# A change to a kernel

A Trainium2 kernel in raw Bass. Each change is traced through the code before it is run; then its result is given, and at the end why.

## The inputs

The reference program's inputs, by name, type and shape:

~~~text
x: float32 [8, 256, 256]
ctx_2048: float32 [8, 77, 512]
mask_BxS2_ik0: int32 [8, 77]
mask_BxS2_if0: int32 [8, 77]
L0_xattn_b: float32 [1]
L0_ffn_gate_w: float32 [256, 8]
L0_ffn_Wg: float32 [8, 256, 704]
L0_ffn_Wu: float32 [8, 256, 704]
L0_ffn_Wd: float32 [8, 704, 256]
L0_ffn_Sg: float32 [256, 352]
L0_ffn_Su: float32 [256, 352]
L0_ffn_Sd: float32 [352, 256]
L1_xattn_W_in: float32 [256, 256]
L1_xattn_b_in: float32 [256]
L1_xattn_g_res: float32 [256]
L1_xattn_g_init: float32 [512]
L1_ffn_gate_w: float32 [32, 256]
L1_ffn_e_bias: float32 [32]
L1_ffn_up_w: float32 [32, 128, 256]
L1_ffn_down_w: float32 [32, 256, 128]
L1_ffn_shared_up_w: float32 [512, 256]
L1_ffn_shared_down_w: float32 [256, 512]
~~~

## The kernel

This version passes the check below. Parts that the changes do not touch are left out, as marked.

~~~python
from contextlib import ExitStack
import numpy as np
import concourse.bass as bass
from concourse import mybir
F32 = mybir.dt.float32
BF16 = mybir.dt.bfloat16
I32 = mybir.dt.int32
U32 = mybir.dt.uint32
ALU = mybir.AluOpType
ACT = mybir.ActivationFunctionType
AX = mybir.AxisListType
P = 128
B, S, D = 8, 256, 256
NT = B * S // P
# ... lines 15 to 20 stand in the diff
E1 = 32
NBLK = NT * 2 + E0 - 1
WE = 4 * I0 + 6 * D
WSH = 4 * IS0 + 3 * D
SC = 4
TOPK = 6
RW = 300
RW0, TRASH0 = D + 4, NBLK * P + P
RK, RC, RT6 = D, D + 8, D + 40
NB1 = (B * S * TOPK + E1 * (P - 1)) // P
TRASH = P * P + P
LOW = -3.0e38
EARLY = 12
LATE = NT - EARLY
EPS = 1e-5
RSQ_MAGIC = 1597463007.0
RSQ_SCALE = 64.0 / 9.0
CHAIN = 9
CI = 0
CL = CI + P
CT = CL + 77
CT2 = CT + 77
CIO = CT2 + 512
CTC = CIO + NBLK
CJ = CTC + 2
CTR = CJ + 1
CIM = CTR + P
CLO = CIM + 16
CT6 = CLO + 64
CT0 = CT6 + NT
NC_ = CT0 + NT
def shape_constants():
    c = np.zeros((P, NC_ + RW), np.float32)
    c[:, CI:CI + P] = np.eye(P, dtype=np.float32)
    eps = np.float32(0.001)
    dt = -np.log(-np.expm1(-eps), dtype=np.float32)
    a = np.exp(-dt, dtype=np.float32)
    b = np.exp(-eps, dtype=np.float32)
    j = np.arange(KV)
    gap = j[None, :] - j[:, None]
    low = np.where(gap >= 0, np.float64(a) ** np.maximum(gap, 0), 0.0) * np.float64(b)
    c[:KV, CL:CL + KV] = np.where(low < 1e-37, 0.0, low)
    c[:KV, CT:CT + KV] = gap >= 0
    t = np.arange(S)
    for k in range(2):
        c[:, CT2 + k * S:CT2 + (k + 1) * S] = (np.arange(P)[:, None] + k * P) <= t[None, :]
        c[:, CTC + k] = np.arange(P) + k * P
    c[:, CIO:CIO + NBLK] = np.arange(NBLK)
    c[:, CJ] = np.arange(P)
    c[:, CTR:CTR + P] = np.arange(P)[:, None] < np.arange(P)[None, :]
    c[:, CIM:CIM + 16] = np.arange(16) * P
    e = np.arange(8)
    c[:, CLO:CLO + 64] = (e[None, :] < e[:, None]).reshape(-1)
    c[:, CT0:CT0 + NT] = (np.arange(NT)[None, :] * P + np.arange(P)[:, None]) * 2 + TRASH0
    c[:, CT6:CT6 + NT] = (np.arange(NT)[None, :] * P + np.arange(P)[:, None]) * TOPK + TRASH
    return c
class Queue:
    def __init__(self, sem):
        self.sem, self.count, self.items, self.met = sem, 0, [], {}
    def __call__(self, fn, *after, sig=True):
        for w in after:
            if w is None:
                continue
            sem, value = w
            if self.met.get(sem.name, 0) < value:
                self.met[sem.name] = value
                self.items.append((None, sem, value))
        self.items.append((fn, self.sem if sig else None, 1))
        if sig:
            self.count += 1
        return (self.sem, self.count)
    def wait(self, w):
        sem, value = w
        if self.met.get(sem.name, 0) < value:
            self.met[sem.name] = value
            self.items.append((None, sem, value))
    def dma(self, fn, sem, value, *after):
        self(fn, *after, sig=False)
        self.items[-1] = (fn, sem, 16)
        return (sem, value)
    def begin(self, n):
        self.number, self.outer, self.parts, self.ends = n, self.items, [], []
        self.at = self.count, dict(self.met)
    def part(self, skipped=0):
        self.count, self.met, self.items = self.at[0], dict(self.at[1]), []
        if skipped:
            self.wait((self.sem, self.count))
            self.items.append((lambda e: e.nop(), self.sem, skipped))
            self.count += skipped
    def keep(self, limit):
        self.parts.append((limit, self.items))
        self.ends.append((self.count, self.met))
    def join(self):
        self.items = self.outer + [(self.number, None, self.parts)]
        self.met = {k: min(m.get(k, 0) for c, m in self.ends) for k in self.ends[0][1]}
    def run(self, eng, items):
        for fn, sem, value in items:
            if isinstance(value, list):
                self.choose(eng, fn(), value)
            elif fn is None:
                eng.wait_ge(sem, value)
            else:
                ins = fn(eng)
                if sem is not None:
                    ins.then_inc(sem, value)
    def choose(self, eng, n, parts):
        limit, items = parts[0]
        if len(parts) == 1:
            self.run(eng, items)
            return
        with eng.If(n <= limit):
            self.run(eng, items)
        with eng.Else():
            self.choose(eng, n, parts[1:])
    def issue(self, eng):
        self.run(eng, self.items)
def build(nc, x, ctxt, mask, plT, b0, gate0, w0, w0s, winT, b_in, g_res, g_init, gate1, e_bias, w1, consts, out):
    xd = x.rearrange("b (s p) d -> p (b s) d", p=P)
    od = out.rearrange("b (s p) d -> p (b s) d", p=P)
    DX = nc.dram_tensor("sorted_x", (NBLK * P, RW0), F32).ap()
    DY = nc.dram_tensor("sorted_y", (TRASH0 + B * S * 2, D), F32).ap()
    DS = nc.dram_tensor("patches", (2, KV + 1, B * D), F32).ap()
    DX1 = nc.dram_tensor("rows_in", (P * P + 1, RW), F32).ap()
    DY1 = nc.dram_tensor("rows_out", (TRASH + B * S * TOPK, D), F32).ap()
    with ExitStack() as st:
        def alloc(st, name, shape, dt=F32):
            return st.enter_context(nc.sbuf_tensor(name, shape, dt))
        def sb(name, shape, dt=F32):
            return alloc(st, name, shape, dt)
        def sem(name):
            return st.enter_context(nc.semaphore(name))
        pe, act, dve, pool, sp = (Queue(sem("s_" + n)) for n in ("pe", "act", "dve", "pool", "sp"))
        X = sb("X", [P, NT, D])
        CC = sb("CC", [P, NC_])
        IDB = sb("IDB", [P, P], BF16)
        TRB = sb("TRB", [P, P], BF16)
        ONB = sb("ONB", [P, P], BF16)
        EB = sb("EB", [P, 32])
        B0 = sb("B0", [P, 1])
        G0 = sb("G0", [P, 2, 8])
        G1 = sb("G1", [P, 2, 32])
        GR = sb("GR", [P, 2])
        BNS = sb("BNS", [P, 4, 6])
        MV = sb("MV", [P, NT, 2])
        VE = sb("VE", [P, NT])
        RS = sb("RS", [P, NT])
        RT = sb("RT", [P, NT])
        RI = sb("RI", [P, NT], I32)
        RI2 = sb("RI2", [P, NT], I32)
        R2 = sb("R2", [P, NT])
        XT = sb("XT", [P, 2, 2, P])
        XTR = sb("XTR", [P, 2, 2, P])
        M8 = sb("M8", [P, 8])
        RD = sb("RD", [P, 8])
        PR = sb("PR", [P, 2, NT])
        SLOT = sb("SLOT", [P, 2, NT], U32)
        TAB = sb("TAB", [1, NBLK + 1], I32)
        PB = st.enter_context(nc.psum_tensor("PB", [P, 8, 512], F32))
        s_x = [sem(f"s_x{i}") for i in range(NG)]
# ... lines 180 to 186 stand in the diff
        s_y6 = [sem(f"s_y6{i}") for i in range(11)]
        s_xs = [sem(f"s_xs{i}") for i in range(3)]
        s_zero, s_spill, s_out = (sem(n) for n in ("s_zero", "s_spill", "s_out"))
        s_sc = [sem(f"s_sc{i}") for i in range(NG)]
        s_ga = [sem(f"s_ga{i}") for i in range(4)]
        ident = CC[:, CI:CI + P]
        one = ExitStack()
        WS = sb("WS", [P, WSH])
        WK = sb("WK", [P, 5152])
        BIG = alloc(one, "BIG", [P, E0, WE])
        ROOM = BIG[:, 5:8, :].rearrange("p e c -> p (e c)")
        CX = ROOM[0:KV, 0:4096].rearrange("k (b d) -> k b d", b=B)
        A = ROOM[:, 4096:8320]
        DPA = ROOM[0:KV + 1, 8320:10368].rearrange("k (b d) -> k b d", b=B)
        SELA = ROOM[0:KV + 1, 10368:12416]
        MB = ROOM[:, 12416:13032]
        SS = WK[:, 0:2 * NH * KV].rearrange("p (a h k) -> p a h k", a=2, h=NH)
        PT = WK[0:KV, 1232:2256]
        OT = WK[:, 2256:2512].rearrange("p (h d) -> p h d", h=NH)
        KB = WK[:, 2512:3744].rearrange("p (b c h k) -> p b c h k", b=2, c=2, h=4)
        VA = WK[0:KV, 3744:4272].rearrange("k (b h d) -> k b h d", b=2, h=NH)
        XN = WK[:, 4272:4784].rearrange("p (a d) -> p a d", a=2)
        MI = WK[:, 0:B * KV].bitcast(I32)
        XNA = BIG[:, 4, 0:NT * RW0].rearrange("p (t d) -> p t d", t=NT)
        PLT = WK[0:KV, 4784:4792]
        PLI = WK[0:KV, 4792:4800].bitcast(I32)
        GI = WK[0:KV, 4800:5056]
        def load(name, k, dst, src, q=sp, *after):
            return q.dma(lambda e: e.dma_start(dst, src), s_in[name], 16 * k, *after)
        t_x = [sp.dma(lambda e: e.dma_start(X[:, 0:4, :], xd[:, 0:4, :]), s_x[0], 16)] + [None] * (NG - 1)
        t_cc = load("cc", 1, CC[:], consts[:, 0:NC_])
        cxd = ctxt.rearrange("b k d -> k b d")
        t_mask = load("mask", 1, MI, mask.rearrange("b k -> (b k)").partition_broadcast(P), act)
        t_b0 = load("b0", 1, B0[:], b0.partition_broadcast(P))
        t_cx = [load("ctx0", 1, CX[:, 0:2, :], cxd[:, 0:2, :], act), load("ctx1", 1, CX[:, 2:B, :], cxd[:, 2:B, :], act)]
        t_pl = load("pl", 1, PLI, plT, act)
        t_gi = load("gi", 1, GI, g_init[0:D].partition_broadcast(KV), act)
        for g in range(1, NG):
            t_x[g] = sp.dma(lambda e, g=g: e.dma_start(X[:, 4 * g:4 * g + 4, :], xd[:, 4 * g:4 * g + 4, :]), s_x[g], 16)
        load("sm", 1, EB[:], e_bias.partition_broadcast(P))
        load("sm", 2, GR[:], g_res)
        load("sm", 3, G0[:], gate0)
        load("sm", 4, G1[:], gate1)
        t_sm = (s_in["sm"], 64)
        t_bin = load("bin", 1, DPA[KV:KV + 1, :, :], b_in.unsqueeze(0).unsqueeze(0).broadcast_to([1, B, D]))
        t_wsh = load("ws", 1, WS[:], w0s)
        t_w = [sp.dma(lambda e, j=j: e.dma_start(BIG[:, j, :], w0[j]), s_w[j], 16) for j in range(4)]
        def whole(steps):
            while True:
                try:
                    next(steps)
                except StopIteration as end:
                    return end.value
        def rsqrt_steps(v, y, *after):
            n, m = v.shape[-1], v.shape[0]
            ri, ri2, rt = RI[0:m, 0:n], RI2[0:m, 0:n], RT[0:m, 0:n]
            t = dve(lambda e: e.tensor_scalar(ri, v.bitcast(I32), 1, None, ALU.logical_shift_right), *after)
            yield 0
            t = dve(lambda e: e.tensor_scalar(ri2, ri, -1.0, RSQ_MAGIC, ALU.mult, ALU.add), t)
            y0 = ri2.bitcast(F32)
            for fn in (lambda e: e.tensor_tensor(rt, y0, y0, ALU.mult),
                       lambda e: e.tensor_tensor(rt, rt, v, ALU.mult),
                       lambda e: e.scalar_tensor_tensor(rt, rt, -10.0 / 3.0, rt, ALU.add, ALU.mult),
                       lambda e: e.scalar_tensor_tensor(y, rt, 5.0, y0, ALU.add, ALU.mult),
                       lambda e: e.scalar_tensor_tensor(rt, y, -0.5 / RSQ_SCALE, y, ALU.mult, ALU.mult),
                       lambda e: e.tensor_tensor(rt, rt, v, ALU.mult),
                       lambda e: e.scalar_tensor_tensor(y, rt, 1.5, y, ALU.add, ALU.mult)):
                yield 0
                t = dve(fn, t)
            return t
        def rsqrt(v, y, *after):
            return whole(rsqrt_steps(v, y, *after))
        t_idb = dve(lambda e: e.tensor_copy(IDB[:], ident), t_cc)
        t_trb = dve(lambda e: e.tensor_copy(TRB[:], CC[:, CTR:CTR + P]), t_cc)
        t_onb = pool(lambda e: e.memset(ONB[:], 1.0))
        t_kb0 = pool(lambda e: e.memset(WK[:, 2512:3744], 0.0))
        t_va0 = pool(lambda e: e.memset(WK[0:KV, 3744:4272], 1.0))
# ... lines 264 to 290 left out
        def first_norm(g):
            for i in range(4 * g, 4 * g + 4):
                dve(lambda e, i=i: e.bn_stats(BNS[:, i % 4, :], X[:, i, :]), t_x[g], *bn[-4:])
            for i in range(4 * g, 4 * g + 4):
                t = dve(lambda e, i=i: e.bn_aggr(MV[:, i, :], BNS[:, i % 4, :]), (dve.sem, dve.count - 3))
# ... lines 296 to 535 left out
        def routing():
# ... lines 537 to 580 left out
            for i in range(NT):
                for k in range(2):
                    pool.dma(lambda e, i=i, k=k: e.indirect_dma_start(
                        out=DX, out_offset=bass.IndirectOffsetOnAxis(ap=SLOT[:, k, i:i + 1], axis=0),
                        in_=XNA[:, i, :], in_offset=None), s_sc[i // 4],
# ... lines 586 to 635 left out
                R[n]["to"] = dve(lambda e: e.tensor_tensor(DEST[:, i:i + 1], DT[:, i % 4, 0:1], DT[:, i % 4, 1:2],
                                                           ALU.add), t, t1)
        def up(n):
            kind, i = items[n]
            if kind == "b":
                if i == 0:
                    for t in (*t_w, Z["tab"]):
                        pe.wait(t)
# ... lines 644 to 681 left out
        def down(n):
# ... lines 683 to 699 left out
            else:
                R[n]["y"] = dve(lambda e: e.tensor_scalar(YS[:, i % 2, :], PB[:, 7, 0:D], DT[:, i % 4, 2:3], None, ALU.mult),
                                R[n]["dn"], r(n - 2, "ys"), Z["pr"], R[n]["w"])
                R[n]["ys"] = pool.dma(lambda e: e.indirect_dma_start(
                    out=DY, out_offset=bass.IndirectOffsetOnAxis(ap=DEST[:, i:i + 1], axis=0),
                    in_=YS[:, i % 2, :], in_offset=None), s_y2[i % 2], 16 * (i // 2 + 1), R[n]["y"], R[n]["to"])
        s_y2 = [sem(f"s_y{i}") for i in range(2)]
# ... lines 707 to 732 left out
        t_clear = (s_pad, 16 * 32)
# ... lines 734 to 761 left out
        XR = sb("XR", [P, NT, RW])
# ... lines 763 to 800 left out
        H3, BK = {}, {}
        def bank(i):
            return (1, 3)[i % 2] if i < GB[1] else 2 + i % 3
# ... lines 804 to 819 left out
        def combine(g):
            a, b = GB[g], GB[g + 1]
# ... lines 822 to 837 left out
        def attend(g):
            a, b = GB[g], GB[g + 1]
# ... lines 840 to 856 left out
                o, k = PB[:, bank(i), D:2 * D], bank(i)
                for c in range(2):
                    pe(lambda e, c=c: e.matmul(o, XP(i)[:, c, :], WIN[:, c, :], start=(c == 0), stop=False),
                       H3[("x", i)], H3["win"], *BK[k])
                t = pe(lambda e: e.matmul(o, SELT[:, i * P:(i + 1) * P], DP[:, i // 2, :], start=False, stop=True),
                       t_dp)
                H3[("m", i)] = t
                t = dve(lambda e: e.tensor_tensor(X[:, i, :], X[:, i, :], o, ALU.add), t)
                BK[k] = (t,)
                return stats(i, t)
            for p in range(a, b, 2):
                two = range(p, min(p + 2, b))
                for i in two:
                    turn(i)
                yield 1
                for i in two:
                    H3["s"] = mul(i)
                    yield i - p
                load_expert(H3["s"])
        def XP(i):
            return (XTW if i % 4 < 2 else XTR)[:, i % 2, :, :]
        def prep(g):
            a, b = GB[g], GB[g + 1]
            H3[("s", g)] = H3["s"]
            t = dve(lambda e: e.tensor_scalar(VE[:, a:b], MV[:, a:b, 1], RSQ_SCALE, RSQ_SCALE * EPS, ALU.mult, ALU.add), H3["s"])
            t = yield from rsqrt_steps(VE[:, a:b], RS[:, a:b], t)
            t = offset(a, b, t)
            load_expert(t)
            yield 1
            for i in range(a, b):
                scaled(i, t, XR[:, i, 0:D])
                yield 0
            yield 1
            def turn(i):
                k, t = turned(i, XR[:, i, 0:D])
                H3[("xt", i)] = act(lambda e: e.activation(XTA[:, :, i * P:(i + 1) * P],
                                                           PB[:, k, 0:D].rearrange("p (c t) -> p c t", c=2), ACT.Copy), t)
                BK[k] = (H3[("xt", i)],)
            def rout(i):
                k = bank(i)
                for c in range(2):
                    t = pe(lambda e, c=c: e.matmul(PB[:, k, 256:288], XTA[:, c, i * P:(i + 1) * P], G1[:, c, :],
                                                   start=(c == 0), stop=(c == 1)), H3[("xt", i)], t_sm, *BK[k])
                H3[("r", g)] = act(lambda e: e.activation(SC_[:, g % 2, i - a, :], PB[:, k, 256:288], ACT.Sigmoid), t,
                                   H3.get(("comb", g - 2)))
                BK[k] = (H3[("r", g)],)
            for step_ in (turn, rout):
                for p in range(a, b, 2):
                    for i in range(p, min(p + 2, b)):
                        step_(i)
                    yield 1
        at_ = [0]
        def room(n, w):
            a = at_[0]
            at_[0] += n * w
            return SCW[:, a:a + n * w].rearrange("p (t e) -> p t e", t=n)
        scb, rep = room(4, 40), room(4, 40)
        mx, sm2 = room(4, 16), room(4, 16)
        gs, gr = room(4, 12), room(4, 12)
        ga, gb = room(4, 8), room(4, 8)
        m8r = room(4, 8)
        smb = room(4, 16).rearrange("p t e -> p (t e)").bitcast(BF16).rearrange("p (t e) -> p t e", t=4)
        cmb, tt = room(4, 32), room(4, 32)
        over = WK[:, 2208:2336].rearrange("p (t e) -> p t e", t=4)
        wide = WK[:, 2048:2176].rearrange("p (e m) -> p e m", e=E1)
        den = room(1, 4).rearrange("p a t -> p (a t)")
        def route_init():
            dve(lambda e: e.memset(SCAN, 0.0))
            for v in (CUR, FREE, EV):
                t = dve(lambda e, v=v: e.memset(v, 0.0))
            t = dve(lambda e: e.memset(EV[:, 0:1], 1.0), t)
            for k in range(4):
                t = dve(lambda e, k=k: e.tensor_scalar(POS[:, 32 * k:32 * k + 32], CC[:, CIO:CIO + 32], float(P),
                                                       float(32 * k * P + 1), ALU.mult, ALU.add), t_cc)
            t = dve(lambda e: e.tensor_scalar(POS, POS, CC[:, CJ:CJ + 1], None, ALU.add), t)
            t = dve(lambda e: e.memset(XR[:, :, RT6:RW], 0.0))
            t = dve(lambda e: e.tensor_copy(XR[:, :, RT6], CC[:, CT6:CT6 + NT]), t)
            H3["ones"] = pool(lambda e: e.memset(ONF, 1.0))
# ... lines 935 to 940 stand in the diff
            count = [0]
            def op(fn, *after):
                count[0] += 1
                return dve(fn, *after)
            def pace():
                return int(count[0] % 5 == 0)
            scr = SC_[:, g % 2, 0:n, :]
            scb_, rep_, mx_, sm_, gs_, gr_, ga_, gb_, smb_, cmb_, tt_, over_ = (
                v[:, 0:n, :] for v in (scb, rep, mx, sm2, gs, gr, ga, gb, smb, cmb, tt, over))
            den_ = den[:, 0:n]
            s32 = scb_[:, :, 0:32]
            pair = s32.rearrange("p t (q w) -> p t q w", w=2)
            s4 = s32.rearrange("p t (q f) -> p t q f", f=4)
            mxp = mx_.rearrange("p t (q w) -> p t q w", w=2)
            smp = sm_.rearrange("p t (q w) -> p t q w", w=2)
            t = op(lambda e: e.tensor_tensor(s32, scr, EB[:].unsqueeze(1).broadcast_to([P, n, 32]), ALU.add),
                   H3[("r", g)], t_sm, H3["ri"])
            yield 0
            t1 = op(lambda e: e.tensor_tensor(mx_, pair[:, :, :, 0], pair[:, :, :, 1], ALU.max), t)
            t2 = op(lambda e: e.tensor_tensor(sm_, pair[:, :, :, 0], pair[:, :, :, 1], ALU.add), t)
            yield 0
            t1 = op(lambda e: e.tensor_tensor(ga_, mxp[:, :, :, 0], mxp[:, :, :, 1], ALU.add), t1)
            t2 = op(lambda e: e.tensor_tensor(gb_, smp[:, :, :, 0], smp[:, :, :, 1], ALU.max), t2)
            yield 0
            t = op(lambda e: e.tensor_tensor(gs_[:, :, 0:8], ga_, gb_, ALU.max), t1, t2)
            yield pace()
            def top(src, dst, k, t):
                for i in range(n):
                    t1 = op(lambda e, i=i: e.max(m8r[:, i, :], src[:, i, :]), t)
                yield pace()
                t1 = op(lambda e: e.memset(m8r[:, 0:n, k:8], LOW), t1)
                yield 0
                for i in range(n):
                    t = op(lambda e, i=i: e.match_replace(dst[:, i, :], m8r[:, i, :], src[:, i, :], LOW), t1)
                yield pace()
                return t
            t = yield from top(gs, gr, 4, t)
            t = op(lambda e: e.tensor_tensor(ga_, gs_[:, :, 0:8], gr_[:, :, 0:8], ALU.is_gt), t)
            yield 0
            t = op(lambda e: e.tensor_tensor(s4, s4, bc(ga_, 4), ALU.mult), t)
            yield pace()
            load_expert(t)
            t = yield from top(scb, rep, TOPK, t)
            t = op(lambda e: e.tensor_tensor(smb_, s32, rep_[:, :, 0:32], ALU.is_gt), t)
            H3[("sm", g)] = t
            load_expert(t)
            yield "picked"
            pe(lambda e: e.matmul(PB[:, 5, 0:32 * n], TRB[:], smb_.rearrange("p t e -> p (t e)"), start=True, stop=False,
                                  skip_group_check=True), t, t_trb, t_onb, H3.get("base"))
            for i in range(n):
                t_rk = pe(lambda e, i=i: e.matmul(PB[:, 5, (i + 1) * 32:(n + 1) * 32], ONB[:],
                                                  smb[:, i, :].unsqueeze(1).broadcast_to([P, n - i, 32]), start=False,
                                                  stop=(i == n - 1), skip_group_check=True))
            yield "ranked"
            t = op(lambda e: e.tensor_tensor(cmb_, smb_, scr, ALU.mult), t)
            H3[("comb", g)] = t
            yield 0
            t = op(lambda e: e.tensor_reduce(den_, cmb_, AX.X, ALU.add), t)
            yield 0
            t = op(lambda e: e.tensor_scalar(den_, den_, 1e-20, None, ALU.add), t)
            yield pace()
            t = op(lambda e: e.reciprocal(den_, den_), t)
            yield 0
            t_cb = op(lambda e: e.scalar_tensor_tensor(XR[:, a:b, RC:RC + 32], cmb_, 2.5, bc(den_, 32), ALU.mult,
                                                       ALU.mult), t)
            yield pace()
            loc, tot = PB[:, 5, 0:32 * n].rearrange("p (t e) -> p t e", t=n), PB[:, 5, 32 * n:32 * n + 32]
            n_new, upto = SCAN[:, 0, 16:48], SCAN[:, 1, 16:48]
            def each(v):
                return v.unsqueeze(1).broadcast_to([P, n, 32])
            t = op(lambda e: e.tensor_tensor(OVER, tot, FREE, ALU.subtract), t_rk, H3.get("base"))
            t_ge = op(lambda e: e.tensor_tensor(over_, loc, each(FREE), ALU.is_ge))
            t = op(lambda e: e.tensor_tensor(wide, bc(OVER, 4), CC[:, CIM:CIM + 4].unsqueeze(1).broadcast_to([P, E1, 4]),
                                             ALU.is_gt), t)
            t_lo = op(lambda e: e.tensor_tensor(tt_, loc, each(CUR), ALU.add))
            t_n = t = op(lambda e: e.tensor_reduce(n_new, wide, AX.X, ALU.add), t)
            t_tg = op(lambda e: e.tensor_tensor(T32, tot, FREE, ALU.is_ge))
            for k, (s_, d_) in enumerate(((0, 1), (1, 2), (2, 1), (1, 2), (2, 1))):
                t = op(lambda e, s_=s_, d_=d_, k=k: e.tensor_tensor(
                    SCAN[:, d_, 16:48], SCAN[:, s_, 16:48], SCAN[:, s_, 16 - (1 << k):48 - (1 << k)], ALU.add), t)
                yield 0
            t_up = t
            load_expert(t)
            t = op(lambda e: e.tensor_tensor(NEW, upto, n_new, ALU.subtract), t)
            t_d = op(lambda e: e.tensor_tensor(DELTA, FREE, CUR, ALU.add))
            t = op(lambda e: e.tensor_scalar(NEW, NEW, float(P), EV[:, 0:1], ALU.mult, ALU.add), t)
            t_d = op(lambda e: e.tensor_tensor(DELTA, NEW, DELTA, ALU.subtract), t, t_d)
            yield 0
            t = op(lambda e: e.tensor_tensor(over_, over_, each(DELTA), ALU.mult), t_d, t_ge)
            t = op(lambda e: e.tensor_tensor(tt_, tt_, over_, ALU.add), t, t_lo)
            yield 0
            t = op(lambda e: e.tensor_tensor(tt_, tt_, smb_, ALU.mult), t)
            yield 0
            for i in range(a, b):
                t1 = op(lambda e, i=i: e.max(XR[:, i, RK:RK + 8], tt[:, i - a, :]), t)
            yield 0
            t = op(lambda e: e.tensor_copy(SLOT1[:, a:b, :], XR[:, a:b, RK:RK + 8]), t1)
            for i in range(a, b):
# ... lines 1039 to 1045 stand in the diff
            t1 = op(lambda e: e.tensor_tensor(CUR, CUR, tot, ALU.add))
            t2 = op(lambda e: e.scalar_tensor_tensor(FREE, n_new, float(P), OVER, ALU.mult, ALU.subtract), t_n)
            t = op(lambda e: e.tensor_tensor(CUR, CUR, T32, ALU.add), t, t1)
            yield 0
            t = op(lambda e: e.tensor_scalar(T32, upto, EV[:, 1:2], CC[:, CJ:CJ + 1], ALU.add, ALU.is_le), t, t_up)
            t = op(lambda e: e.tensor_reduce(EV[:, 2:3], T32, AX.X, ALU.add), t)
            t = op(lambda e: e.scalar_tensor_tensor(EV[:, 3:4], EV[:, 2:3], float(E1), EV[:, 2:3], ALU.is_lt, ALU.mult), t)
            t = op(lambda e: e.tensor_tensor(EV[:, 4:5], EV[:, 4:5], EV[:, 3:4], ALU.add), t)
            op(lambda e: e.scalar_tensor_tensor(EV[:, 0:1], upto[:, 31:32], float(P), EV[:, 0:1], ALU.mult, ALU.add))
            H3["base"] = op(lambda e: e.tensor_tensor(EV[:, 1:2], EV[:, 1:2], upto[:, 31:32], ALU.add), t)
            yield 1
        def slot(*gens):
            live = [x for x in gens if x is not None]
            while live:
                for x in list(live):
                    if next(x, 1):
                        live.remove(x)
        for q_ in queues:
            q_.begin(lambda q_=q_: n_of[q_])
        state = list(items), [dict(x_) for x_ in R], list(bn), dict(regs), list(unloaded)
        for n_blocks in BLOCKS:
            items[:] = state[0][:EARLY + n_blocks] + state[0][EARLY + NBLK:]
            R[:] = [dict(x_) for x_ in state[1][:EARLY + n_blocks]] + [dict() for _ in range(LATE)]
            bn[:], unloaded[:] = state[2], state[4]
            LB, N = EARLY + n_blocks - 1, len(items)
            for q_ in queues:
                q_.part((NBLK - n_blocks) * per_block[q_])
            blocks(SPLIT, LB + 2)
            t_ys = [R[LB]["ys"], R[LB - 1]["ys"], R[LB]["y"]]
            for q_ in (act, dve, pool, sp):
                q_.wait(R[LB]["dn"])
            H3.clear()
            BK.clear()
            BK.update({1: (R[LB]["sg"],), 3: (R[LB]["h"],)})
            t_win = load("win", 1, WIN[:], winT, sp)
            for i in range(4):
                gather(i)
            load("dp", 1, R16[0:KV + 1, 0:2048], DS[0], sp)
            load("dp", 2, SELT, DS[1], sp)
            t_dp = (s_in["dp"], 32)
            t_w1s = sp.dma(lambda e: e.dma_start(W1S[:], w1[0:SC].rearrange("c p n -> p c n")), s_w1[4], 16)
            steps = combine(0)
            for n in range(LB + 2, N):
                block_iteration(n)
                if n == LB + 2:
                    down(n - 1)
                    for k in range(2):
                        H3["win"] = dve(lambda e, k=k: e.tensor_scalar(WIN[:, k, :], WIN[:, k, :], GR[:, k:k + 1], None,
                                                                       ALU.mult), t_win, t_sm)
                    route_init()
                elif n < N - 1:
                    slot(steps)
                    down(n - 1)
                    whole(steps)
                    steps = attend(0)
                else:
                    act(lambda e: e.activation(RD[:, 0:1], CC[:, CJ:CJ + 1], ACT.Sigmoid), t_cc, t_att)
                    for k in range(CHAIN):
                        next(steps)
                    down(n - 1)
            block_iteration(N)
            for k in range(GB[1]):
                next(steps)
            down(N - 1)
            last1 = (R[N - 1]["dn"], R[N - 1]["y"])
            for q_ in (act, dve, pool):
                for t in last1:
                    q_.wait(t)
            for q_ in queues:
                q_.keep(n_blocks)
        for q_ in queues:
            q_.join()
        t_ys = ()
        route_pads()
        whole(steps)
        def begin(g, rest):
            a, b = GB[g], GB[g + 1]
            own, ahead = prep(g), None
            for k in range(CHAIN + b - a):
                next(own)
                next(rest, None)
            whole(rest)
            if g + 1 < NR:
                whole(combine(g + 1))
                ahead = attend(g + 1)
                for k in range(CHAIN):
                    next(ahead)
            whole(own)
            if g + 1 < NR:
                for k in range(GB[g + 2] - b + 1):
                    next(ahead)
            return ahead
        ahead = begin(0, iter(()))
        for t in (R[N - 1]["sg"], R[N - 1]["h"], R[N - 1]["hta"], R[N - 1]["xt"], R[N - 1]["y"], *BK[1], *BK[3]):
            pe.wait(t)
        units = [(c, g) for g in range(NR) for c in range(SC)]
        rec = [dict() for _ in units]
        drained = [None] * NR
        group_of = {i: g for g in range(NR) for i in range(GB[g], GB[g + 1])}
        def up1(n):
            c, g = units[n]
            lo, hi = GB[g] * P, GB[g + 1] * P
            b, q, o = n % 2, rec[n], rec[n - 2] if n >= 2 else {}
            for k in range(2):
                q["up"] = pe(lambda e, k=k: e.matmul(PB[:, b, 0:hi - lo], W1S[:, c, k * P:(k + 1) * P],
                                                     XTA[:, k, lo:hi], start=(k == 0), stop=(k == 1)),
                             t_w1s, H3[("xt", GB[g + 1] - 1)], o.get("sg"))
            q["sg"] = act(lambda e: e.activation(SG[:, b, 0:hi - lo], PB[:, b, 0:hi - lo], ACT.Relu), q["up"], o.get("h"))
            q["h"] = act(lambda e: e.activation(HF[:, b, 0:hi - lo], SG[:, b, 0:hi - lo], ACT.Square), q["sg"], o.get("dn"))
        def down1(n):
            c, g = units[n]
            a, m = GB[g], GB[g + 1] - GB[g]
            b, q = n % 2, rec[n]
            for t4 in range(m):
                q["dn"] = pe(lambda e, t4=t4: e.matmul(
                    PB[:, 6 + t4 // 2, (t4 % 2) * D:(t4 % 2 + 1) * D],
                    HF[:, b, t4 * P:(t4 + 1) * P], W1S[:, c, 256:512],
                    start=(c == 0 and t4 % 2 == 0), stop=False, skip_group_check=True),
                    q["h"], drained[g - 1] if g and c == 0 else None)
            if c == SC - 1:
                for t4 in range(m):
                    t = pe(lambda e, t4=t4: e.matmul(PB[:, 6 + t4 // 2, (t4 % 2) * D:(t4 % 2 + 1) * D], ident,
                                                     X[:, a + t4, :], start=False, stop=True, skip_group_check=True),
                           H3[("s", g)])
                drained[g] = act(lambda e: e.activation(
                    X[:, a:a + m, :], PB[:, 6:8, :].rearrange("p a (t d) -> p (a t) d", t=2)[:, 0:m, :], ACT.Copy), t)
        def reach(steps, mark):
            while next(steps) != mark:
                pass
        for g in range(NR):
            u, steps = 3 * g, route(g)
            if ahead is not None:
                next(ahead)
            up1(u)
            reach(steps, "picked")
            if ahead is not None:
                for k in range(2):
                    next(ahead)
            reach(steps, "ranked")
            down1(u)
            reach(steps, "slots")
            if ahead is None:
                whole(steps)
                break
            whole(ahead)
            up1(u + 1)
            up1(u + 2)
            down1(u + 1)
            down1(u + 2)
# ... lines 1195 to 1200 stand in the diff
                down1(n - 1)
            if n == first:
                t = dve(lambda e: e.tensor_scalar(D2, ident, EV[:, 4:5], None, ALU.mult), H3["base"])
                t = pe(lambda e: e.matmul(PB[:, 4, 0:P], ONF, D2, start=True, stop=True), t, H3["ones"], *BK[4])
                t_meta = dve(lambda e: e.tensor_copy(EBK, PB[:, 4, 0:P]), t)
        e4, pack = EBK[0:1, :].rearrange("p (q j) -> p q j", j=4), OVER[0:1, :]
        t = dve(lambda e: e.scalar_tensor_tensor(pack, e4[:, :, 3], float(E1), e4[:, :, 2], ALU.mult, ALU.add), t_meta)
        for j in (1, 0):
            t = dve(lambda e, j=j: e.scalar_tensor_tensor(pack, pack, float(E1), e4[:, :, j], ALU.mult, ALU.add), t)
        t_tabe = dve(lambda e: e.tensor_copy(TABE[:, 0:32], pack), t)
        PAGES = EV[0:1, 5:6].bitcast(I32)
        t_pages = dve(lambda e: e.tensor_copy(PAGES, EV[0:1, 1:2]), H3["base"])
        for q_ in queues:
            read_number(q_, PAGES, t_pages)
        NPR = P // 2
        G = [dict() for _ in range(NPR)]
        MQ, XL_, YT = {}, {}, {}
        packed = {}
        def pr(s, what):
            return G[s].get(what) if 0 <= s < NPR else None
        def fetch1(s):
# ... lines 1222 to 1228 stand in the diff
                for k in range(2):
                    G[s]["T"] = pe(lambda e, j=j, k=k: e.transpose(
                        PB[:, s % 2, (2 * j + k) * P:(2 * j + k + 1) * P], XB[:, (2 * s + j) % 12, k * P:(k + 1) * P],
                        ident), XL_[2 * s + j], pr(s - 2, "xt"), rec[-2 + s % 2]["sg"])
            G[s]["xt"] = act(lambda e: e.activation(XTB[:, s % 3, :, :, :].rearrange("p a k t -> p (a k t)"),
                                                    PB[:, s % 2, :], ACT.Copy), G[s]["T"], pr(s - 3, "U"))
        def meta1(q):
            a, m = 4 * q, q % 2
            xb = XB[:, a % 12:a % 12 + 4, :]
            ready = [XL_[b] for b in range(a, a + 4)]
            t = dve(lambda e: e.tensor_tensor(K8[:, m, :, :], xb[:, :, RK:RK + 8], bc(POS[:, a:a + 4], 8), ALU.is_gt),
                    t_meta, *ready)
            t2 = dve(lambda e: e.tensor_tensor(OH[:, m, :, :], iota(32, 4), bc(EBK[:, a:a + 4], 32), ALU.is_equal))
            t = dve(lambda e: e.tensor_reduce(KK[:, m, :], K8[:, m, :, :], AX.X, ALU.add), t)
            t2 = dve(lambda e: e.tensor_tensor(OH[:, m, :, :], OH[:, m, :, :], xb[:, :, RC:RC + 32], ALU.mult), t2)
            t1 = dve(lambda e: e.tensor_tensor(PT6[:, m, :], xb[:, :, RT6], POS[:, a:a + 4], ALU.max))
            t = dve(lambda e: e.tensor_tensor(DST[:, a:a + 4], PT6[:, m, :], KK[:, m, :], ALU.add), t, t1)
            MQ[q] = dve(lambda e: e.tensor_reduce(WT[:, a:a + 4], OH[:, m, :, :], AX.X, ALU.add), t2)
        def four_experts(queue, q):
            def load_(e):
                packed[queue, q] = e.value_load(TABE[0:1, q:q + 1], min_val=0, max_val=E1 ** 4 - 1)
            queue(load_, t_tabe, *(t_w1e if q == 0 else ()), sig=False)
        def expert(queue, b):
            return (packed[queue, b // 4] >> (5 * (b % 4))) & (E1 - 1)
        def w1e(b, lo, hi):
            return W1E[:, bass.ds(expert(pe, b), 1), lo:hi].rearrange("p e c -> p (e c)")
        def weights2(s):
            for j in range(2):
                G[s]["w", j] = dve(lambda e, j=j: e.tensor_copy(
                    WUP[:, s % 2, j, :], W1E[:, bass.ds(expert(dve, 2 * s + j), 1), 0:256].rearrange("p e c -> p (e c)")),
                    pr(s - 2, "U"))
        def up2(s):
            for j in range(2):
                for k in range(2):
                    G[s]["U"] = pe(lambda e, j=j, k=k: e.matmul(
                        PB[:, 4 + s % 4, j * P:(j + 1) * P], WUP[:, s % 2, j, k * P:(k + 1) * P], XTB[:, s % 3, j, k, :],
                        start=(k == 0), stop=(k == 1)), G[s]["xt"], G[s]["w", j], pr(s - 4, "h"), H3["base"], t_meta,
                        drained[NR - 1] if s % 4 > 1 else None)
        def square2(s):
            u = PB[:, 4 + s % 4, 0:256]
            ht = HT1[:, s % 3, :, :].rearrange("p b c -> p (b c)")
            G[s]["sg"] = act(lambda e: e.activation(ht, u, ACT.Relu), G[s]["U"], pr(s - 3, "D"))
            G[s]["h"] = dve(lambda e: e.tensor_tensor(ht, ht, u, ALU.mult), G[s]["sg"])
        def down2(s):
            for j in range(2):
                b = 2 * s + j
                G[s]["D"] = pe(lambda e, b=b, j=j: e.matmul(PB[:, 2 + s % 2, j * D:(j + 1) * D], HT1[:, s % 3, j, :],
                                                            w1e(b, 256, 512), start=True, stop=True),
                               G[s]["h"], pr(s - 2, "y"), *BK[2], *BK[3])
            for j in range(2):
                b = 2 * s + j
                G[s]["y"] = act(lambda e, b=b, j=j: e.activation(
                    YB[b // 8 % 2][:, b % 8, :], PB[:, 2 + s % 2, j * D:(j + 1) * D], ACT.Copy, scale=WT[:, b:b + 1]),
                    G[s]["D"], YT.get(b - 16), MQ[s // 2], H3[("g", NT - 1)])
            for b in (2 * s, 2 * s + 1):
                YT[b] = pool.dma(lambda e, b=b: e.indirect_dma_start(
                    out=DY1, out_offset=bass.IndirectOffsetOnAxis(ap=DST[:, b:b + 1], axis=0),
                    in_=YB[b // 8 % 2][:, b % 8, :], in_offset=None), s_yb[b % 16], 16 * (b // 16 + 1), G[s]["y"], MQ[s // 2])
        Y6 = ([XTA[:].rearrange("p a t -> p (a t)")[:, 1536 * k:1536 * k + 1536] for k in range(2)]
              + [XR[:].rearrange("p t c -> p (t c)")[:, 1536 * k:1536 * k + 1536] for k in range(3)]
              + [W1E[:].rearrange("p e c -> p (e c)")[:, 1536 * k:1536 * k + 1536] for k in range(6)])
        y6d = DY1[TRASH:TRASH + B * S * TOPK, :].rearrange("(t p k) d -> t p (k d)", p=P, k=TOPK)
        last6, ends = {}, {}
        def place(i):
            return i % 5 if i < 10 else i - 5
        def fetch6(i):
            pages = 6 * GB[group_of[i] + 1] + 31
            last6[("l", i)] = sp.dma(
                lambda e: e.dma_start(Y6[place(i)], y6d[i]), s_y6[place(i)], 16 * (i // 5 + 1 if i < 10 else 1),
                last6.get(i - 5) if i < 10 else G[last_pair[0]]["D"], rec[-1]["up"],
                *([YT[b] for b in range(pages - 15, pages + 1)] if pages < 112 else
                  [YT[2 * last_pair[0] - 14 + k] for k in range(16)]))
        def sum_dve(i):
            y = Y6[place(i)]
            t = dve(lambda e: e.tensor_tensor(y[:, 0:3 * D], y[:, 0:3 * D], y[:, 3 * D:6 * D], ALU.add), last6[("l", i)])
            t = dve(lambda e: e.tensor_tensor(y[:, 0:D], y[:, 0:D], y[:, D:2 * D], ALU.add), t)
            yield
# ... lines 1306 to 1309 left out
        def sum_pe(i):
# ... lines 1311 to 1315 left out
            t = pe(lambda e: e.matmul(o, ident, X[:, i, :], start=False, stop=True), drained[NR - 1])
# ... lines 1317 to 1377 left out
        before = [[dict(x_) for x_ in G]] + [dict(d) for d in shared_state[1:]]
# ... lines 1379 to 1452 left out
~~~

## The check

Each version is built for the chip and then run in the instruction-level simulator with its race detector on. The run must end, and the outputs must be finite and agree with the reference within bounds. A version can fail by a data race, a semaphore race, a deadlock, NaN or inf, wrong values, a read of memory that it has not written, or a refusal by the build. The simulator fills memory that was never written with NaN and refuses most reads of bytes that still belong to an earlier tile.

## Change 1, to the kernel above

~~~diff
--- before.py
+++ after.py
@@ -15,6 +15,7 @@
 NG = NT // 4
 GB = (0, 4, 8, 12, NT)
 NR = len(GB) - 1
+HELD = 16
 KV = 77
 NH, DH = 8, 32
 E0, I0, IS0 = 8, 704, 352
@@ -180,7 +181,9 @@
         s_in = {n: sem("s_in_" + n) for n in ("cc", "b0", "ctx0", "ctx1", "mask", "pl", "sm", "gi", "bin", "win", "ws", "w5", "w4", "dp")}
         s_w = [sem(f"s_w{i}") for i in range(4)]
         s_w1 = [sem(f"s_w1{i}") for i in range(5)]
-        s_row = [sem(f"s_row{i}") for i in range(NR)]
+        s_row = [sem(f"s_row{i}") for i in range(NR + 1)]
+        row_waits = [(s_row[g], 16 * 6 * (GB[g + 1] - GB[g])) for g in range(NR - 1)] + [(s_row[NR - 1], 16 * HELD),
+                     (s_row[NR], 16 * (6 * (NT - GB[NR - 1]) - HELD))]
         s_pad = sem("s_pad")
         s_xb = [sem(f"s_xb{i}") for i in range(6)]
         s_yb = [sem(f"s_yb{i}") for i in range(16)]
@@ -935,6 +938,8 @@
         def route_pads():
             for v in (scb[:, :, 32:40], gs[:, :, 8:12]):
                 H3["ri"] = dve(lambda e, v=v: e.memset(v, LOW))
+        def row_signal(g, k):
+            return (s_row[NR], 16 * (k - HELD + 1)) if g == NR - 1 and k >= HELD else (s_row[g], 16 * (k + 1))
         def route(g):
             a, b = GB[g], GB[g + 1]
             n = b - a
@@ -1039,7 +1044,7 @@
                 for j in range(TOPK):
                     pool.dma(lambda e, i=i, j=j: e.indirect_dma_start(
                         out=DX1, out_offset=bass.IndirectOffsetOnAxis(ap=SLOT1[:, i, j:j + 1], axis=0),
-                        in_=XR[:, i, :], in_offset=None), s_row[g], 16 * (6 * (i - a) + j + 1), t, t_cb, t_clear)
+                        in_=XR[:, i, :], in_offset=None), *row_signal(g, 6 * (i - a) + j), t, t_cb, t_clear)
             load_expert(t)
             yield "slots"
             t = op(lambda e: e.tensor_tensor(T32, T32, DELTA, ALU.mult), t_d, t_tg)
@@ -1195,6 +1200,8 @@
             ahead = begin(g + 1, steps)
         first = 3 * NR - 2
         for n in range(first, len(units) + 1):
+            if n == len(units) - 1:
+                pe.wait(row_waits[NR - 1])
             if n < len(units):
                 up1(n)
             if n > first:
@@ -1222,7 +1229,7 @@
             a = 2 * s % 12
             XL_[2 * s] = XL_[2 * s + 1] = sp.dma(lambda e: e.dma_start(
                 XB[:, a:a + 2, :], DX1[1 + 2 * s * P:1 + (2 * s + 2) * P, :].rearrange("(n p) d -> p n d", p=P)),
-                s_xb[s % 6], 16 * (s // 6 + 1), H3[("m", NT - 1)], *[(s_row[g], 16 * 6 * (GB[g + 1] - GB[g])) for g in range(NR)],
+                s_xb[s % 6], 16 * (s // 6 + 1), H3[("m", NT - 1)], *row_waits,
                 pr(s - 6, "T"), MQ.get((s - 6) // 2))
         def turn1(s):
             for j in range(2):
~~~

### Trace

1. The hunks, in order.
 - `HELD = 16` is a new module constant.
 - `s_row` grows from `NR` to `NR + 1` semaphores, and `row_waits` is a new list of (semaphore, value) pairs.
 - `row_signal(g, k)` is a new helper that picks the semaphore and running count of scatter k of group g.
 - In `route`, the 24 scatters per group into DX1 take their semaphore from `row_signal` in place of `s_row[g]`.
 - In the last unit loop, `pe.wait(row_waits[NR - 1])` is added when `n == len(units) - 1`.
 - In `fetch1`, the list of row waits becomes `*row_waits`.
 No buffer, bank, shape or address changes.

2. Constants and names. `GB = (0, 4, 8, 12, NT)` with `NT = 8 * 256 // 128 = 16`, so `NR = 4`. `HELD` is at module level. `row_waits` is built in `build` right after `s_row`, with `GB` and `NT` already defined. `row_signal` is defined at the level of `route`, ahead of its definition and its calls. All names exist before their first use.

3. Semaphore count. The printed lists give 5 queue semaphores, then 4 + 14 + 4 + 5 + 5 + 1 + 6 + 16 + 11 + 3 + 3 + 4 + 4 + 2, which is 87 in all. The Trainium skill's overview page gives 256 hardware semaphores per core; some of them are reserved. One more, named `s_row4`, collides with no printed name and fits easily, even allowing for some in omitted lines.

4. Values of `row_waits`. For g = 0, 1, 2 each pair is (s_row[g], 16 * 6 * 4 = 384). Then comes (s_row[3], 16 * 16 = 256), then (s_row[4], 16 * (6 * 4 - 16) = 128). The list has five entries, and `row_waits[NR - 1]` is index 3, the 256 on s_row[3].

5. Values of `row_signal`. In `route`, k is `6 * (i - a) + j`.
 - Group 0, k = 0: `g == NR - 1` is false, so (s_row[0], 16). At k = 23 it is (s_row[0], 384), the same as the old `16 * (6 * (i - a) + j + 1)`.
 - Group 3, k = 0 (i = 12, j = 0): (s_row[3], 16). At k = 15 (i = 14, j = 3) it is (s_row[3], 256).
 - k = 16 (i = 14, j = 4): (s_row[4], 16). The last, k = 23 (i = 15, j = 5), gives (s_row[4], 128).
 Sixteen DMAs feed s_row[3] and eight feed s_row[4]. The totals 256 and 128 equal the waits exactly.

6. The call form. `pool.dma(lambda ..., *row_signal(...), t, t_cb, t_clear)` meets `def dma(self, fn, sem, value, *after)`: the star supplies `sem` and `value`, and the other three fall into `after`. `dma` stores `(fn, sem, 16)`, so each scatter still increments by 16 and the value only goes into the returned pair. The lambda still binds i and j as defaults.

7. Can the new PE wait be met by the wrong increments? The Trainium skill's DMA page says that DMAs in flight on one semaphore make a partial count ambiguous, because engines of a later DMA can fill it. Were the 24 scatters still on one semaphore, a wait at 256 could be met by a mixture of all 24. Here only 16 scatters touch s_row[3], each adding 16, so 256 is reached only when every one has contributed fully. The same holds for 128 on s_row[4]. No printed line waits on any intermediate value of `s_row`. This closes on `if g == NR - 1 and k >= HELD`.

8. Does `fetch1` still wait for every row of DX1? Its DMA reads DX1 rows that any group may have scattered. It now takes five waits: 384, 384, 384, 256 and 128, covering 24 + 24 + 24 + 16 + 8 = 96 scatters, which is 16 tiles times 6. Had s_row[4] been left out, the last eight scatters would be unordered with the read; it is the fifth entry. The star expansion sits between `H3[("m", NT - 1)]` and `pr(s - 6, "T")`, all in `after`, so the argument form is legal.

9. Reuse of XR. `Y6` places 2 to 4 lie over XR, the scatters' source, and `fetch6` writes there on sp. The `fetch1` DMAs are on the same sp queue, and with `Queue` the waits are sequencer instructions that sp must pass. Every scatter has completed by the time sp issues a `fetch1`. How `fetch1` and `fetch6` are interleaved is in the omitted lines, but the set of scatters covered by sp's waits is as large as before.

10. When does PE meet the new wait? `first = 3 * NR - 2 = 10` and `len(units) = 16`. Trip n = 10 runs `up1(10)`, no `down1`, and the D2 matmul. A middle trip n = 12 runs `up1(12)` and `down1(11)`. At n = 15 the wait comes first, then `up1(15)` and `down1(14)`. At n = 16 only `down1(15)` runs. The wait is added once and is reached.

11. Can that wait close a cycle? PE stops before `up1(15)` until sixteen scatters of group 3 land. They sit on pool, waiting for `t` (the SLOT1 copy on dve), `t_cb` (the weights on dve) and `t_clear` (s_pad). Those dve operations need `t_rk`, the rank matmuls of `route(3)`, and earlier `H3["base"]`. In the g = 3 trip, `reach(steps, "ranked")` places the rank matmuls in PE's queue, then `down1(9)`, then `reach(steps, "slots")` and `whole(steps)`. All are ahead of trip 10. The pool scatters are also enqueued there.

12. Does anything earlier on dve or pool need PE work behind the wait? `up1` and `down1` use only pe and act. The dve items queued before the SLOT1 copy were built before `up1(15)` existed, so no token of a later PE instruction can be in their `after`. The same holds for pool items ahead of the scatters. The wait edge points back in build order only, which cannot form a cycle. The body of `load_expert` is left out, but its calls in `route` also precede.

13. Bookkeeping in `Queue`. `pe.wait` appends `(None, sem, 256)` and records `met["s_row3"] = 256` for PE. The first branch set has ended with `join`, so this lands in the outer items and runs on every path. A later `join` takes the minimum over its ends, so a value met before `begin` survives correctly. `pe.wait` adds no signal, so PE's counter and every later token are unchanged.

14. Neighbours on PE. Before the wait stands `down1(13)`, after it `up1(15)`, whose waits `t_w1s`, `H3[("xt", 15)]` and `o.get("sg")` are kept. An added stall removes no ordering; banks 0 and 1 remain guarded by `o.get("sg")`, and bank 6 by `drained[2]`.

15. Weighing. The split changes no data and adds a backward wait. The riskiest access is the `fetch1` read of DX1, closed by `(s_row[NR], 16 * (6 * (NT - GB[NR - 1]) - HELD))` in `row_waits`. The riskiest wait is PE's 256, closed by the separate semaphore. A residual risk is an unseen use of `s_row` in the omitted lines. The forecast is that this version passes.

Verdict before the run: it passes the check (chance of passing: 93 in 100).

### Result

The version passed the check. It also gave the right result on a Trainium2 chip.

## Why change 1 passed

A near version failed with a semaphore race:

~~~text
SemaphoreRace: PE (I-8652) waits for semaphore $135 s_row3 >= 256, which can be met by Pool (I-20865) (incremented it to 16), Pool (I-20868) (incremented it to 32), Pool (I-20871) (incremented it to 48), Pool (I-20874) (incremented it to 64), Pool (I-20877) (incremented it to 80), Pool (I-20880) (incremented it to 96), Pool (I-20883) (incremented it to 112), Pool (I-20886) (incremented it to 128), Pool (I-20889) (incremented it to 144), Pool (I-20892) (incremented it to 160), Pool (I-20895) (incremented it to 176), Pool (I-20898) (incremented it to 192), Pool (I-20901) (incremented it to 208), Pool (I-20904) (incremented it to 224), Pool (I-20907) (incremented it to 240), Pool (I-20910) (inc [cut]
~~~

From that version to this one (the hunks that bear on the fault; one other is left out):

~~~diff
--- before.py
+++ after.py
@@ -181,5 +182,7 @@
         s_w = [sem(f"s_w{i}") for i in range(4)]
         s_w1 = [sem(f"s_w1{i}") for i in range(5)]
-        s_row = [sem(f"s_row{i}") for i in range(NR)]
+        s_row = [sem(f"s_row{i}") for i in range(NR + 1)]
+        row_waits = [(s_row[g], 16 * 6 * (GB[g + 1] - GB[g])) for g in range(NR - 1)] + [(s_row[NR - 1], 16 * HELD),
+                     (s_row[NR], 16 * (6 * (NT - GB[NR - 1]) - HELD))]
         s_pad = sem("s_pad")
         s_xb = [sem(f"s_xb{i}") for i in range(6)]
@@ -936,4 +939,6 @@
             for v in (scb[:, :, 32:40], gs[:, :, 8:12]):
                 H3["ri"] = dve(lambda e, v=v: e.memset(v, LOW))
+        def row_signal(g, k):
+            return (s_row[NR], 16 * (k - HELD + 1)) if g == NR - 1 and k >= HELD else (s_row[g], 16 * (k + 1))
         def route(g):
             a, b = GB[g], GB[g + 1]
@@ -1040,5 +1045,5 @@
                     pool.dma(lambda e, i=i, j=j: e.indirect_dma_start(
                         out=DX1, out_offset=bass.IndirectOffsetOnAxis(ap=SLOT1[:, i, j:j + 1], axis=0),
-                        in_=XR[:, i, :], in_offset=None), s_row[g], 16 * (6 * (i - a) + j + 1), t, t_cb, t_clear)
+                        in_=XR[:, i, :], in_offset=None), *row_signal(g, 6 * (i - a) + j), t, t_cb, t_clear)
             load_expert(t)
             yield "slots"
@@ -1197,5 +1202,5 @@
         for n in range(first, len(units) + 1):
             if n == len(units) - 1:
-                pe.wait((s_row[NR - 1], 16 * 16))
+                pe.wait(row_waits[NR - 1])
             if n < len(units):
                 up1(n)
@@ -1225,5 +1230,5 @@
             XL_[2 * s] = XL_[2 * s + 1] = sp.dma(lambda e: e.dma_start(
                 XB[:, a:a + 2, :], DX1[1 + 2 * s * P:1 + (2 * s + 2) * P, :].rearrange("(n p) d -> p n d", p=P)),
-                s_xb[s % 6], 16 * (s // 6 + 1), H3[("m", NT - 1)], *[(s_row[g], 16 * 6 * (GB[g + 1] - GB[g])) for g in range(NR)],
+                s_xb[s % 6], 16 * (s // 6 + 1), H3[("m", NT - 1)], *row_waits,
                 pr(s - 6, "T"), MQ.get((s - 6) // 2))
         def turn1(s):
~~~

The weak point is the wait added to PE before `up1(15)`: it needs only part of group 3's 24 scatters. The near version put all 24 on s_row3 and waited with `pe.wait((s_row[NR - 1], 16 * 16))`. The message rejects that very wait, `s_row3 >= 256`, listing Pool increments that could meet it; the list is cut, so its full membership is unseen.

The rule comes from the message and from the Trainium skill's DMA page: with several DMAs in flight on one semaphore, an intermediate count does not say which have landed, because increments of later ones can fill it. Sixteen times 16 could be reached by a mixture of 24.

Here `row_signal` sends k = 0 to 15 to s_row3 and k = 16 to 23 to s_row4. Then 256 is s_row3's final total, 16 DMAs times 16, and 128 is s_row4's. `*row_waits` keeps `fetch1` behind all 96 scatters.

In the starting kernel s_row3 had 24 scatters too, but the printed wait was its full 384, so no printed wait was on a partial count. PE's wait points to scatters queued in `route(3)` before trip 10, so the printed lines show no cycle. This version ran correctly on the chip; the near version on the chip: not run.

The trace in hindsight. The forecast was right. Step 7 decided it: it asked whether later increments could meet PE's 256 and closed it on the separate semaphore, which is what the near version lacked. Steps 4, 5 and 8 recount: 384 three times, then 256 and 128, covering 24 + 24 + 24 + 16 + 8 = 96 scatters. Step 3's 87 also recounts from its listed terms. Step 11 is too broad in one clause: of the dve operations it names, only the chain of the SLOT1 copy waits on `t_rk`; the chain of `t_cb` does not. Steps 9 and 12 rested partly on left-out lines: how `fetch6` is interleaved with `fetch1`, and the body of `load_expert`. The pass settles, for the paths that this run took, the doubts about a cycle and about an unseen use of `s_row`.

To carry over. When a wait is added for only some of the DMAs that share a semaphore, check that its value is the total of everything that increments that semaphore, apart from increments ordered after the wait or after the increments that it counts; if the remainder is moved to another semaphore, check that the full consumer waits on both.
